# A change to a kernel

A Trainium2 kernel in raw Bass. Each change is traced through the code before it is run; then its result is given, and at the end why.

## The inputs

From the reference program:

~~~python
kernel_name = 'mk_flamingo_gated_d2_seqx_r4_04c359'
~~~

The reference program's inputs, by name, type and shape:

~~~text
x: float32 [16, 100, 256]
ctx_1024: float32 [16, 361, 256]
mask_Bx1x1xS2_ff0: float32 [16, 1, 1, 361]
g_xattn: float32 [2]
g_ffn: float32 [2]
L0_xattn_Wq: float32 [256, 1024]
L0_xattn_bq: float32 [1024]
L0_xattn_Wk: float32 [256, 1024]
L0_xattn_bk: float32 [1024]
L0_xattn_Wv: float32 [256, 1024]
L0_xattn_bv: float32 [1024]
L0_xattn_Wo: float32 [1024, 256]
L0_xattn_bo: float32 [256]
L0_xattn_ln_gamma: float32 [256]
L0_xattn_ln_beta: float32 [256]
L0_ffn_router_w: float32 [8, 256]
L0_ffn_router_b: float32 [8]
L0_ffn_lang_w: float32 [4, 256]
L0_ffn_lang_b: float32 [4]
L0_ffn_w1: float32 [8, 256, 1024]
L0_ffn_b1: float32 [8, 1024]
L0_ffn_w2: float32 [8, 1024, 256]
L0_ffn_b2: float32 [8, 256]
L1_xattn_Wq: float32 [256, 256]
L1_xattn_bq: float32 [256]
L1_xattn_Wk: float32 [256, 256]
L1_xattn_bk: float32 [256]
L1_xattn_Wv: float32 [256, 256]
L1_xattn_bv: float32 [256]
L1_xattn_Wo: float32 [256, 256]
L1_xattn_bo: float32 [256]
L1_ffn_gate_w: float32 [8, 256]
L1_ffn_up_w: float32 [8, 256, 256]
L1_ffn_up_b: float32 [8, 256]
L1_ffn_down_w: float32 [8, 256, 256]
L1_ffn_down_b: float32 [8, 256]
L1_ffn_sh_up_w: float32 [256, 256]
L1_ffn_sh_up_b: float32 [256]
L1_ffn_sh_down_w: float32 [256, 256]
L1_ffn_sh_down_b: float32 [256]
~~~

## The kernel

This version passes the check below. Parts that the changes do not touch are left out, as marked.

~~~python
from contextlib import ExitStack
import concourse.bass as bass
from concourse import mybir
F32 = mybir.dt.float32
F32R = mybir.dt.float32r
U32 = mybir.dt.uint32
ALU = mybir.AluOpType
ACT = mybir.ActivationFunctionType
AX = mybir.AxisListType
P = 128
B, S, D = 16, 100, 256
NTOK = B * S
SC = 361
H = 16
DC = D // P
# ... lines 16 to 22 left out
E = 8
HID0, HID1 = 1024, 256
HC0, HC1 = HID0 // P, HID1 // P
TC = 400
NTC = NTOK // TC
BPC = TC // S
LN_EPS = 1e-5
# ... lines 30 to 40 left out
def wait(eng, sem, value):
    if isinstance(value, int) and value <= 0:
        return
    eng.wait_ge(sem, value)
# ... lines 45 to 48 left out
    for sem, value in waits:
# ... lines 50 to 56 left out
def allocate_persistent(nc, ctx, t):
    def sb(name, shape, dt=F32):
        return ctx.enter_context(nc.sbuf_tensor(name, shape, dt))
    t.x = sb("x_rows", [S, B, D])
    t.xT = [sb(f"xnormT_{k}", [P, DC, NTOK], F32R) for k in ("hi", "lo")]
    t.ident = sb("identity", [P, P])
# ... lines 63 to 66 left out
    t.tanh_g = sb("tanh_g", [S, 4])
    t.minus_half = sb("minus_half", [S, B])
    t.mv0 = sb("mean_var0", [S, B, 2])
    t.rstd0 = sb("rstd0", [S, B])
    t.xn = sb("xnorm_rows", [S, D])
def prepare(nc, t, dram, inputs):
    with ExitStack() as ctx:
        def sem(name):
            return ctx.enter_context(nc.semaphore(name))
# ... lines 76 to 79 left out
        turned, high_ready, low_ready = sem("pre_turned"), sem("pre_high"), sem("pre_low")
        stats_ready, ident_ready = sem("pre_stats_ready"), sem("pre_ident_ready")
        weights_low, q_low = sem("pre_weights_low"), sem("pre_q_low")
        stats = ctx.enter_context(nc.sbuf_tensor("pre_stats", [S, B, 6], F32))
        var_eps = ctx.enter_context(nc.sbuf_tensor("pre_var_eps", [S, B], F32))
        xn = [ctx.enter_context(nc.sbuf_tensor(f"pre_xn{k}", [S, D], F32)) for k in range(4)]
        ps = [ctx.enter_context(nc.psum_tensor(f"pre_ps{k}", [P, DC, S], F32)) for k in range(4)]
# ... lines 87 to 90 left out
        def _(sp):
# ... lines 92 to 100 left out
            sp.wait_ge(inputs.rows_in, 64)
        @block.gpsimd
        def _(pool):
            pool.memset(t.ident[:], 0.0).then_inc(pool_own, 1)
            pool.memset(t.minus_half[:], -0.5).then_inc(pool_own, 1)
# ... lines 106 to 120 left out
        def _(act):
            act.wait_ge(g_in, 32)
            act.activation(t.tanh_g[:], t.gate_rows[:], ACT.Tanh).then_inc(act_own, 1)
# ... lines 124 to 131 left out
            for b in range(B):
# ... lines 133 to 136 left out
                act.wait_ge(turned, b + 1)
                act.copy(t.xT[0][:, :, b * S:(b + 1) * S], ps[b % 4][:]).then_inc(high_ready, 1)
        @block.vector
        def _(dve):
            for k in range(2):
                dve.wait_ge(x_in[k], 16)
                for b in range(k * HALF, (k + 1) * HALF):
                    dve.bn_stats(stats[:, b, :], t.x[:, b, :]).then_inc(dve_own, 1)
# ... lines 145 to 148 left out
            for b in range(B + 2):
# ... lines 150 to 152 left out
                if b < B:
                    if b >= 4:
                        dve.wait_ge(turned, b - 3)
                    dve.tensor_scalar(xn[b % 4][:], t.x[:, b, :], t.mv0[:, b, 0:1], t.rstd0[:, b:b + 1],
                                      ALU.subtract, ALU.mult).then_inc(xn_ready, 1)
                if b >= 2:
                    c = b - 2
                    dve.wait_ge(high_ready, c + 1)
                    cols = slice(c * S, (c + 1) * S)
                    dve.tensor_tensor(t.xT[1][:, :, cols], ps[c % 4][:], t.xT[0][:, :, cols].bitcast(F32),
                                      ALU.subtract).then_inc(low_ready, 1)
            inputs.split_low(dve, "q", q_low)
        @block.tensor
        def _(pe):
            pe.wait_ge(ident_ready, 1)
            for b in range(B):
# ... lines 169 to 173 left out
                ins.then_inc(turned, 1)
LAG_T, LAG_V = 2, 3
RING = 3
PAIRS = B // 2
class Job:
    def __init__(self, part, kind, batch, args, step):
        self.part, self.kind, self.batch, self.args, self.step = part, kind, batch, args, step
# ... lines 181 to 217 left out
    if odd and h in (1, 3):
# ... lines 219 to 222 left out
class Plan:
    def __init__(self, side_jobs, prologue, act_kinds, dve_kinds):
        self.kinds = {"act": act_kinds, "dve": dve_kinds}
        self.jobs, count = [], {"all": 0, "act": 0, "dve": 0}
        for part in PARTS:
            if part == "last":
                for key in count:
                    count[key] += (PAIRS - 3) * self.per[key]
            before = dict(count)
            for where, (kind, batch, args) in self._listed(part, side_jobs, prologue):
                job = Job(part, kind, batch, args, where)
                job.n, job.n_act, job.n_dve = count["all"], count["act"], count["dve"]
                count["all"] += 1
                count["act"] += kind in act_kinds
                count["dve"] += kind in dve_kinds
                self.jobs.append(job)
            if part == "middle":
                self.per = {key: count[key] - before[key] for key in count}
                assert self.per["all"] % RING == 0
# ... lines 242 to 258 left out
    def before(self, job, far=RING):
# ... lines 260 to 268 left out
class AttentionInputs:
    def __init__(self, nc, ctx, t, dram, layer):
        L0 = layer == 0
        n = f"a{layer}_"
        nch = CH0 if L0 else DC
        width = nch * P
        def sb(name, shape, dt=F32):
            return ctx.enter_context(nc.sbuf_tensor(n + name, shape, dt))
        def parts(name, shape):
            return [sb(f"{name}_{k}", shape, F32R) for k in ("hi", "lo")]
        def sem(name):
            return ctx.enter_context(nc.semaphore(n + name))
        self.nc, self.t, self.dram, self.n = nc, t, dram, n
        self.L0, self.nch, self.width, self.pre = L0, nch, width, f"L{layer}_xattn_"
        self.wq, self.wk, self.wv = (parts(w, [P, DC, width]) for w in ("wq", "wk", "wv"))
        self.wo = parts("wo", [P, nch, D])
        self.ctx_raw = sb("ctx_raw", [P, DC, SC])
        self.cT = [parts(f"ctxT{k}", [P, DC, CW]) for k in range(2)]
        self.bv_rows, self.bo_rows = sb("bv_rows", [S, width]), sb("bo_rows", [S, D])
        if L0:
            self.gamma, self.beta = sb("gamma_rows", [S, D]), sb("beta_rows", [S, D])
        self.w_in = {k: sem(f"w{k}_loaded") for k in "kqvo"}
        self.w_high, self.rows_in = sem("weights_high"), sem("rows_loaded")
        self.ctx_in, self.ctx_high, self.ctx_low = sem("ctx_loaded"), sem("ctx_high"), sem("ctx_low")
        self.scale = {"k": 1.0, "q": DK0 ** -0.5 if L0 else -(DK1 ** -0.5), "v": 1.0, "o": 1.0}
        self.parts = {"k": self.wk, "q": self.wq, "v": self.wv, "o": self.wo}
# ... lines 295 to 297 left out
    def load(self, sp):
# ... lines 299 to 305 left out
        sp.dma_start(self.bo_rows[:], self.dram[self.pre + "bo"].to_broadcast([S, D])).then_inc(self.rows_in, 16)
# ... lines 307 to 311 left out
    def split_context_high(self, act):
        act.wait_ge(self.ctx_in, 16)
        act.copy(self.cT[0][0][:, :, 0:SC], self.ctx_raw[:]).then_inc(self.ctx_high, 1)
    def split_context_low(self, pool):
        pool.wait_ge(self.ctx_high, 1)
        pool.tensor_tensor(self.cT[0][1][:, :, 0:SC], self.ctx_raw[:], self.cT[0][0][:, :, 0:SC].bitcast(F32),
                           ALU.subtract).then_inc(self.ctx_low, 1)
# ... lines 319 to 331 left out
def attention(nc, t, dram, layer, inputs):
# ... lines 333 to 349 left out
    with ExitStack() as ctx:
        def sb(name, shape, dt=F32):
            return ctx.enter_context(nc.sbuf_tensor(n + name, shape, dt))
        def ps(name):
            return ctx.enter_context(nc.psum_tensor(n + name, [P, 512], F32))
        def parts(name, shape):
            return [sb(f"{name}_{k}", shape, F32R) for k in ("hi", "lo")]
        def sem(name):
            return ctx.enter_context(nc.semaphore(n + name))
# ... lines 359 to 370 left out
        stats = sb("bn_stats", [S, 2, 6])
        mv = sb("mean_var", [S, 2, 2])
        var_eps = sb("var_eps", [S, 2])
        rstd = sb("rstd", [S, 2])
# ... lines 375 to 396 left out
        turned, av = sem("probs_turned"), sem("values_done")
# ... lines 398 to 423 left out
        def steps(name):
            if name == "prologue":
                return []
            return [(local, h) for local in range(1 if name == "tail" else 2) for h in range(H)]
# ... lines 428 to 441 left out
        def _(sp):
            def load_context(b):
                wait(sp, ctx_high, b)
                wait(sp, ctx_low, b)
# ... lines 446 to 448 left out
            def load_mask(b, k):
                wait(sp, mask_ready, b - 1)
# ... lines 451 to 462 left out
        def _(pe):
            def job(name, pair, j):
                b = 2 * pair + j.batch
                bank, old = r_ps[j.n % RING], plan.before(j)
# ... lines 467 to 483 left out
                elif j.kind == "Q":
                    c, half = j.args
                    m = 2 * S if half is None else S
                    cols = xcols(b + (half or 0), m)
# ... lines 488 to 509 left out
            def scores_of(name, pair, local, h):
# ... lines 511 to 519 left out
                wait(pe, exped if L0 else neg_max, g - 1)
# ... lines 521 to 528 left out
            def turn(name, pair, local, h):
# ... lines 530 to 536 left out
                ins.then_inc(turned, 1)
            def values(name, pair, local, h):
                pe.wait_ge(*copied_at(pair, local, h))
                if h % hpo == 0:
                    wait(pe, o_scaled, o_per * (2 * pair + local) + h // hpo)
# ... lines 542 to 565 left out
        def _(pool):
# ... lines 567 to 582 left out
            if L0:
                pool.tensor_scalar(gamma[:], gamma[:], t.tanh_g[:, 0:1], None, ALU.mult).then_inc(scaled, 1)
                pool.tensor_scalar(beta[:], beta[:], t.tanh_g[:, 0:1], None, ALU.mult).then_inc(scaled, 1)
                pool.wait_ge(scaled, 2)
            base = 0 if L0 else 3
            def split_low(b, k):
                pool.wait_ge(ctx_high, b + 1)
                pool.tensor_tensor(cT[k][1][:, :, 0:SC], ctx_raw[:], cT[k][0][:, :, 0:SC].bitcast(F32),
                                   ALU.subtract).then_inc(ctx_low, 1)
            def inverse_root(k, stats_sem, out_sem, b, links):
                wait_apart(pool, (stats_sem, b + 1))
                pool.tensor_scalar(var_eps[:, k:k + 1], mv[:, k, 1:2], LN_EPS, None, ALU.add).then_inc(pool_chain, 1)
                pool.wait_ge(pool_chain, links + 1)
                pool.tensor_tensor(rstd[:, k:k + 1], var_eps[:, k:k + 1], t.minus_half[:, 0:1],
                                   ALU.pow).then_inc(out_sem, 1)
            def add_bv(pair, local, half):
                cols = slice(half * 512, half * 512 + 512) if L0 else slice(0, width)
                pool.wait_ge(o_scaled, o_per * (2 * pair + local) + half + 1)
                pool.tensor_tensor(o_rows[:, cols], o_rows[:, cols], bv_rows[:, cols], ALU.add).then_inc(o_biased, 1)
            def mask_queries(pair, local):
                for c in range(nch):
                    pool.wait_ge(q_parts, nch * pair + c + 1)
                    wait(pool, scores, G(pair, local, 0) - H)
# ... lines 606 to 612 left out
            def enlarge_mask(b, k, loads):
                wait_apart(pool, (mask_in[k], 16 * loads), (neg_max, H * (b - 1)))
                pool.tensor_scalar(mask_big[k][:], mask_rows[k][:], 1e9, None, ALU.mult).then_inc(mask_ready, 1)
            def part(name, pair):
# ... lines 617 to 623 left out
                for local, h in steps(name):
# ... lines 625 to 628 left out
                    if L0 and h == 6 and p is not None:
                        pool.wait_ge(base_norm, p + 1)
                        pool.tensor_tensor(xn_bo[:], xn_bo[:], bo_rows[:], ALU.add).then_inc(base_ready, 1)
# ... lines 632 to 635 left out
                    if L0 and h == 11 and p is not None:
                        pool.wait_ge(z_ready, p + 1)
                        pool.tensor_tensor(z[:], z[:], gamma[:], ALU.mult).then_inc(pool_chain, 1)
                        pool.wait_ge(pool_chain, base + 4 * p + 2)
                        pool.tensor_tensor(z[:], z[:], beta[:], ALU.add).then_inc(pool_chain, 1)
                        pool.wait_ge(pool_chain, base + 4 * p + 3)
                        pool.tensor_tensor(brow(p), brow(p), z[:], ALU.add).then_inc(x_ready, 1)
# ... lines 643 to 655 left out
        def _(act):
            biases = {"K": t.bias[:, slice(*span(f"bk{layer}"))], "Q": t.bq0s if L0 else t.bq1s}
            def split_high(b, k):
# ... lines 659 to 661 left out
                act.copy(cT[k][0][:, :, 0:SC], ctx_raw[:]).then_inc(ctx_high, 1)
            def probabilities(name, pair, local, h):
                g = G(pair, local, h)
                act.wait_ge(neg_max, g + 1)
                wait(act, turned, g - 3)
# ... lines 667 to 673 left out
            def copy_turned(pair, local, h):
                g = G(pair, local, h)
                act.wait_ge(turned, g + 1)
                wait(act, av, g - 3)
                act.copy(pT[h % 4][:], t_ps[h % 2][0:KR, 0:KT * S].rearrange("k (t s) -> k t s", s=S))\
                   .then_inc(copied[1], 1)
            def read(name, pair, j):
# ... lines 681 to 683 left out
                bank = r_ps[j.n % RING]
# ... lines 685 to 689 left out
                elif j.kind == "Q":
# ... lines 691 to 693 left out
                    if not L0:
                        wait(act, q_parts, nch * (pair + int(j.batch == 2) - 1) + c + 1)
# ... lines 696 to 726 left out
        def _(dve):
# ... lines 728 to 732 left out
            def maximum(name, pair, local, h):
                g = G(pair, local, h)
                if L0:
                    dve.wait_ge(scores, g + 1)
                    wait(dve, exped, g - 3)
# ... lines 738 to 745 left out
            def copy_turned(pair, local, h):
                g = G(pair, local, h)
                dve.wait_ge(turned, g + 1)
                wait(dve, av, g - 3)
                dve.tensor_copy(pT[h % 4][:], t_ps[h % 2][0:KR, 0:KT * S].rearrange("k (t s) -> k t s", s=S))\
                   .then_inc(copied[0], 1)
            def scale_o(pair, local, half):
                m, b = hpo, 2 * pair + local
                dve.wait_ge(av, H * b + hpo * (half + 1))
                wait(dve, o_scaled, o_per * b + half)
# ... lines 756 to 760 left out
                dve.tensor_tensor(to, o[:, :, 0:dv], row_inv[:, 0:m, None].to_broadcast([S, m, dv]),
                                  ALU.mult).then_inc(o_scaled, 1)
            def read(name, pair, j):
                b = 2 * pair + j.batch
                bank = r_ps[j.n % RING]
                if j.kind == "Q" and not L0:
# ... lines 767 to 769 left out
                    wait(dve, q_masked, 2 * nch * (pair + int(j.batch == 2)))
                    dve.tensor_copy(q_part[0][:, c, :], q_flat[:, c, :]).then_inc(q_high, 1)
                    dve.wait_ge(q_high, k + 1)
                    dve.tensor_tensor(q_part[1][:, c, :], q_flat[:, c, :], q_part[0][:, c, :].bitcast(F32),
                                      ALU.subtract).then_inc(q_parts, 1)
# ... lines 775 to 800 left out
                elif j.kind == "OP":
# ... lines 802 to 806 left out
                    if not L0:
                        dve.scalar_tensor_tensor(out=brow(b), in0=y[:], scalar=t.tanh_g[:, 1:2], in1=brow(b),
                                                 op0=ALU.mult, op1=ALU.add).then_inc(x_ready, 1)
# ... lines 810 to 815 left out
            def mean_var(k, rows, b, at, out):
                link(dve.bn_stats(stats[:, k, :], rows), b, at)
                dve.bn_aggr(mv[:, k, :], stats[:, k, :]).then_inc(out, 1)
            def part(name, pair):
# ... lines 820 to 823 left out
                for local, h in steps(name):
# ... lines 825 to 832 left out
                    if p is not None:
# ... lines 834 to 848 left out
                        if h == 13:
                            dve.wait_ge(x_rstd, p + 1)
                            dve.tensor_scalar(t.xn[:], brow(p), mv[:, 1, 0:1], rstd[:, 1:2],
                                              ALU.subtract, ALU.mult).then_inc(xn_ready, 1)
# ... lines 853 to 855 left out
class Router:
    LAST = 8
    def __init__(self, nc, ctx, t, dram, layer, banks):
        def sb(name, shape, dt=F32):
            return ctx.enter_context(nc.sbuf_tensor(n + name, shape, dt))
        def sem(name):
            return ctx.enter_context(nc.semaphore(n + name))
        n = f"r{layer}_"
        self.t, self.dram, self.layer, self.banks = t, dram, layer, banks
        self.nr = nr = NR if layer == 0 else E
        self.w_raw = sb("w_raw", [P, DC, nr])
        self.w = [sb(f"w_{k}", [P, DC, nr], F32R) for k in ("hi", "lo")]
        self.bias = sb("bias_rows", [S, nr])
        self.logitT = sb("logitT", [nr, NTOK])
        self.logit = sb("logit", [S, B, nr])
        self.prob = sb("prob", [S, B, E])
        self.lang = sb("lang", [S, B, 4])
        self.mix = sb("mix", [S, B, 4])
        self.one = sb("one_per_token", [S, B])
        self.inv = sb("inverse", [S, B])
        self.top = sb("top8", [S, B, E])
        self.index = sb("index", [S, B, E], U32)
        self.index_f = sb("index_f", [S, B, 2])
        self.iota = sb("iota", [S, E])
        self.hit = [sb(f"hit{k}", [S, B, E]) for k in range(2)]
        self.gates = sb("gates", [S, B, E])
        self.w_in, self.w_split, self.chain = sem("w_loaded"), sem("w_split"), sem("dve_chain")
        self.logits_done, self.logits_read, self.logit_turned = (
            sem("logits_done"), sem("logits_read"), sem("logit_turned"))
        self.ask_exp, self.exp_done = sem("ask_exp"), sem("exp_done")
        self.gates_ready, self.gates_turned, self.gatesT_ready, self.gates_out = (
            sem("gates_ready"), sem("gates_turned"), sem("gatesT_ready"), sem("gates_stored"))
        self.links = 0
# ... lines 889 to 894 left out
    def store_gates(self, sp):
        sp.wait_ge(self.gatesT_ready, NTC)
# ... lines 897 to 907 left out
    def turn_logits(self, pe):
        pe.wait_ge(self.logits_read, NTC)
# ... lines 910 to 949 left out
    def softmax_start(self, dve, to, x, m):
        self.link(dve, dve.tensor_reduce(self.one[:], x, AX.X, ALU.max))
        dve.tensor_tensor(to, x, self.per_token(self.one, m), ALU.subtract).then_inc(self.ask_exp, 1)
# ... lines 953 to 960 left out
    def stage(self, dve, k):
        L0, logit, mix, lang, prob, top = self.layer == 0, self.logit, self.mix, self.lang, self.prob, self.top
        turned = self.banks[0][0:S, 0:B * self.nr].rearrange("s (b e) -> s b e", e=self.nr)
# ... lines 964 to 971 left out
        if L0 and k == 1:
            self.softmax_end(dve, lang[:], 4, 0)
            self.link(dve, dve.tensor_tensor(mix[:, :, 0:3], lang[:, :, 0:3], lang[:, :, 1:4], ALU.add))
            self.link(dve, dve.tensor_copy(mix[:, :, 3:4], lang[:, :, 3:4]))
        if k == 2:
            if L0:
                for e in range(0, E, 4):
                    ins = dve.scalar_tensor_tensor(out=logit[:, :, e:e + 4], in0=mix[:], scalar=0.1,
                                                   in1=logit[:, :, e:e + 4], op0=ALU.mult, op1=ALU.add)
                self.link(dve, ins)
            self.softmax_start(dve, prob[:], logit[:, :, 0:E], E)
        if k == 3:
            self.softmax_end(dve, prob[:], E, 1 if L0 else 0)
# ... lines 985 to 992 left out
        if k == 6:
            dve.tensor_copy(self.index_f[:], self.index[:, :, 0:2])
            self.link(dve, dve.tensor_tensor(self.one[:], top[:, :, 0], top[:, :, 1], ALU.add))
            if not L0:
                self.link(dve, dve.tensor_scalar(self.one[:], self.one[:], 1e-20, None, ALU.add))
            self.link(dve, dve.reciprocal(self.inv[:], self.one[:]))
        if k == 7:
            dve.tensor_tensor(top[:, :, 0:2], top[:, :, 0:2], self.per_token(self.inv, 2), ALU.mult)
            for i in range(2):
                ins = dve.tensor_tensor(self.hit[i][:], self.iota[:, None, :].to_broadcast([S, B, E]),
                                        self.per_token(self.index_f[:, :, i], E), ALU.is_equal)
            self.link(dve, ins)
        if k == 8:
            for i in range(2):
                ins = dve.tensor_tensor(self.hit[i][:], self.hit[i][:], self.per_token(top[:, :, i], E), ALU.mult)
# ... lines 1008 to 1014 stand in the diff
        def sb(name, shape, dt=F32):
            return ctx.enter_context(nc.sbuf_tensor(n + name, shape, dt))
        def ps(name):
            return ctx.enter_context(nc.psum_tensor(n + name, [P, 512], F32))
        def sem(name):
            return ctx.enter_context(nc.semaphore(n + name))
        w1 = [[sb(f"w1_{k}{p}", [P, DC, HID0], F32R) for p in ("hi", "lo")] for k in range(2)]
        w2 = [[sb(f"w2_{k}{p}", [P, HC0, D], F32R) for p in ("hi", "lo")] for k in range(2)]
        raw = [sb(f"w_raw{k}", [P, 1024]) for k in range(4)]
        b2 = sb("b2_rows", [E, D])
        gate = [sb(f"gate{k}", [P, NTOK]) for k in range(2)]
        h = [sb(f"hidden{k}", [P, TC]) for k in range(4)]
        h_parts = [[sb(f"hidden{k}{p}", [P, TC], F32R) for p in ("hi", "lo")] for k in range(4)]
        gated = [sb(f"gated{k}", [P, TC]) for k in range(DC)]
        h_ps = [ps(f"ps_hidden{k}") for k in range(2)]
        spare = [ps(f"ps_spare{k}") for k in range(2)]
        y_ps = [[ps(f"ps_y{k}{d}") for d in range(DC)] for k in range(2)]
        raw_in = [sem(f"raw_in{k}") for k in range(4)]
        w_high, w_low, b2_in = sem("w_high"), sem("w_low"), sem("b2_loaded")
        gate_in = [sem(f"gate_loaded{k}") for k in range(2)]
        init_done, init_read = sem("init_done"), sem("init_read")
        hidden, activated, high, split = sem("hidden_done"), sem("activated"), sem("hidden_high"), sem("hidden_split")
# ... lines 1037 to 1046 stand in the diff
                part("middle", i)
            part("last", E // 2 - 1)
            part("tail", E // 2)
        def steps(name):
            return [(e, c, k) for e in range(2) for c in range(NTC) for k in range(HC0)]
        def step_no(pair, e, c, k):
            return 2 * STEPS * pair + STEPS * e + HC0 * c + k
        @block.sync
        def _(sp):
            def load(e, k):
                wait(sp, w_low, 4 * e + k - 3)
                e_ = slice(e, e + 1) if isinstance(e, int) else bass.ds(e, 1)
# ... lines 1059 to 1061 left out
                else:
                    rows = slice((k - 2) * 4 * P, (k - 1) * 4 * P)
                    sp.dma_start(raw[k][:].rearrange("p (c d) -> p c d", d=D),
                                 dram["L0_ffn_w2"][e_, rows, :].rearrange("a (c p) d -> p (a c) d", p=P))\
                        .then_inc(raw_in[k], 16)
            def load_gate(e, slot):
                wait(sp, y_read, NTC * (e - 1))
# ... lines 1069 to 1079 left out
            with sp.Fori(1, E // 2) as i:
# ... lines 1081 to 1086 left out
        def raw_piece(k):
            return raw[k][:] if k < 2 else raw[k][:].rearrange("p (c d) -> p c d", d=D)
        @block.gpsimd
        def _(pool):
            def low(e, slot, k):
                pool.wait_ge(w_high, 4 * e + k + 1)
                to = w_piece(slot, k)
                pool.tensor_tensor(to[1], raw_piece(k), to[0].bitcast(F32), ALU.subtract).then_inc(w_low, 1)
            def add_up(name, pair, e, c):
                m = NTC * (2 * pair + e) + c
                if name == "first" and m < NTC:
                    pool.wait_ge(init_read, DC * (m + 1))
                for d in range(DC):
                    pool.wait_ge(y_read, m + 1)
                    acc = t.accT[:, d, c * TC:(c + 1) * TC]
                    ins = pool.tensor_tensor(acc, acc, gated[d][:], ALU.add)
                ins.then_inc(summed, 1)
            for k in range(4):
                low(0, 0, k)
            def part(name, pair):
                for e, c in ((e, c) for e in range(2) for c in range(NTC)):
                    if name == "tail":
                        if (e, c) == (0, 0):
                            add_up(name, pair, -1, NTC - 1)
                        continue
                    if not (name == "first" and e == 0 and c == 0):
# ... lines 1113 to 1118 stand in the diff
            def high_of(e, slot, k):
                act.wait_ge(raw_in[k], 16 * (e + 1))
                wait(act, y_done, STEPS * (e - 1))
                act.copy(w_piece(slot, k)[0], raw_piece(k)).then_inc(w_high, 1)
# ... lines 1123 to 1129 stand in the diff
                    b = t.bias[:, at:at + 1] if isinstance(at, int) else t.bias[:, bass.ds(at, 1)]
                    act.activation(h[k % 4][:], h_ps[k % 2][:, 0:TC], ACT.Gelu, bias=b).then_inc(activated, 1)
                    if k == 5 and not (name == "last" and e == 1):
                        high_of(2 * pair + e + 1, 1 - e, c)
                    if name == "first" and s in EXP_AT:
                        router.exponents(act, EXP_AT[s])
                    if name == "first" and s - 1 in INIT_AT:
                        c = INIT_AT[s - 1]
                        act.wait_ge(init_done, c + 1)
                        for d in range(DC):
                            ins = act.copy(t.accT[:, d, c * TC:(c + 1) * TC], spare[d][:, 0:TC])
                            ins.then_inc(init_read, 1)
            walk(act, part)
        @block.vector
# ... lines 1144 to 1149 stand in the diff
                dve.wait_ge(gate_in[e % 2], 16 * (pair + 1 + e // 2))
                wait(dve, summed, m)
                for d in range(DC):
                    ins = dve.tensor_tensor(gated[d][:], y_ps[c % 2][d][:, 0:TC],
                                            gate[e % 2][:, c * TC:(c + 1) * TC], ALU.mult)
                ins.then_inc(y_read, 1)
            def part(name, pair):
                for e, c, k in steps(name):
# ... lines 1158 to 1163 stand in the diff
                        router.copy_gates(dve, COPY_AT[s])
                    dve.wait_ge(activated, s + 1)
                    wait(dve, y_done, s - 3)
                    dve.tensor_copy(h_parts[k % 4][0][:], h[k % 4][:]).then_inc(high, 1)
                    dve.wait_ge(high, s + 1)
                    dve.tensor_tensor(h_parts[k % 4][1][:], h[k % 4][:], h_parts[k % 4][0][:].bitcast(F32),
                                      ALU.subtract).then_inc(split, 1)
                    if k == 2 and not (name == "first" and e == 0 and c <= 1):
                        read_y(pair, e if c else e - 1, (c - 1) % NTC)
                    if name == "first" and (e, c, k) == (0, 2, 0):
# ... lines 1174 to 1179 stand in the diff
            router.logits(pe)
            router.turn_logits(pe)
            def start_sums(c):
                if c == 0:
                    pe.wait_ge(b2_in, 16)
                    pe.wait_ge(router.gatesT_ready, NTC)
                wait(pe, init_read, DC * c)
                for d in range(DC):
                    ins = pe.matmul(spare[d][:, 0:TC], b2[:, d * P:(d + 1) * P],
                                    t.gatesT[:, c * TC:(c + 1) * TC], start=True, stop=True)
                ins.then_inc(init_done, 1)
            def hidden_of(pair, e, c, k):
# ... lines 1192 to 1194 left out
                wait(pe, activated, s - 1)
                for d in range(DC):
                    ins = three_pass(pe, h_ps[k % 2][:, 0:TC], [x[:, d, k * P:(k + 1) * P] for x in w1[e]],
                                     [x[:, d, c * TC:(c + 1) * TC] for x in t.xT], d == 0, d == DC - 1)
                ins.then_inc(hidden, 1)
            def output_of(pair, e, c, k):
                s = step_no(pair, e, c, k)
                m = NTC * (2 * pair + e) + c
                pe.wait_ge(split, s + 1)
                if k == 0:
                    wait(pe, y_read, m - 1)
                for d in range(DC):
                    ins = three_pass(pe, y_ps[c % 2][d][:, 0:TC], [x[:, k, d * P:(d + 1) * P] for x in w2[e % 2]],
                                     [x[:] for x in h_parts[k % 4]], k == 0, k == HC0 - 1)
                ins.then_inc(y_done, 1)
            def part(name, pair):
                for e, c, k in steps(name):
# ... lines 1212 to 1217 stand in the diff
                    output_of(pair, back // STEPS, back % STEPS // HC0, back % HC0)
                    if name == "first" and s in TURN_AT:
                        router.turn_gates(pe, TURN_AT[s])
# ... lines 1221 to 1241 stand in the diff
        @block.sync
        def _(sp):
            inputs.load(sp)
# ... lines 1245 to 1303 stand in the diff
        @block.scalar
        def _(act):
# ... lines 1306 to 1314 stand in the diff
    W = DC * HID1 + HC1 * D
    n = "e1_"
    with ExitStack() as ctx:
        def sb(name, shape, dt=F32):
            return ctx.enter_context(nc.sbuf_tensor(n + name, shape, dt))
        def ps(name):
            return ctx.enter_context(nc.psum_tensor(n + name, [P, 512], F32))
        def sem(name):
            return ctx.enter_context(nc.semaphore(n + name))
        w = [sb(f"w_{p}", [P, NE, W], F32R) for p in ("hi", "lo")]
        raw = [sb(f"w_raw{k}", [P, W]) for k in range(2)]
        b2 = sb("b2_rows", [E, D])
        gate = [sb(f"gate{k}", [P, E, TC]) for k in range(2)]
# ... lines 1328 to 1332 left out
        y_ps = [[ps(f"ps_y{k}{d}") for d in range(DC)] for k in range(2)]
# ... lines 1334 to 1337 left out
        hidden, activated, gated, high, split = (
            sem("hidden_done"), sem("activated"), sem("gated"), sem("hidden_high"), sem("hidden_split"))
        y_done, y_read, turned, x_done, stored = (
            sem("y_done"), sem("y_read"), sem("turned"), sem("x_done"), sem("stored"))
        router = Router(nc, ctx, t, dram, 1, h_ps)
        with nc.Block() as block:
            @block.sync
            def _(sp):
                def load(e):
# ... lines 1347 to 1349 left out
                    a = dram["L1_ffn_up_w"][e] if e < E else dram["L1_ffn_sh_up_w"]
# ... lines 1351 to 1361 left out
            def _(pool):
                for e in range(NE):
                    pool.wait_ge(w_high, e + 1)
                    pool.tensor_tensor(w[1][:, e, :], raw[e % 2][:], w[0][:, e, :].bitcast(F32),
                                       ALU.subtract).then_inc(w_low, 1)
            @block.scalar
            def _(act):
                def high_of(e):
                    act.wait_ge(raw_in[e % 2], 32 * (e // 2 + 1))
                    act.copy(w[0][:, e, :], raw[e % 2][:]).then_inc(w_high, 1)
# ... lines 1372 to 1397 left out
        steps = [(e, k) for e in range(NE) for k in range(HC1)]
        @block.sync
        def _(sp):
            def load_gates(c):
                wait(sp, gated, E * HC1 * (c - 1))
# ... lines 1403 to 1406 left out
            for b in range(B):
                sp.wait_ge(x_done, b + 1)
# ... lines 1409 to 1411 left out
        def _(act):
            def read_y(c):
                act.wait_ge(y_done, STEPS * (c + 1))
                wait(act, turned, BPC * c)
# ... lines 1416 to 1420 left out
            def part(name, c):
                for e, k in steps if name != "tail" else ():
                    s = STEPS * c + HC1 * e + k
                    act.wait_ge(hidden, s + 1)
                    wait(act, split, s - 2)
# ... lines 1426 to 1434 left out
        def _(dve):
            def finish(b):
                dve.wait_ge(turned, b + 1)
                dve.scalar_tensor_tensor(out=t.x[:, b, :], in0=o_ps[0:S, 0:D], scalar=t.tanh_g[:, 3:4],
                                         in1=t.x[:, b, :], op0=ALU.mult, op1=ALU.add).then_inc(x_done, 1)
            def part(name, c):
                for e, k in steps if name != "tail" else ():
                    s = STEPS * c + HC1 * e + k
                    dve.wait_ge(activated, s + 1)
                    wait(dve, y_done, s - 2)
                    src = h[s % 3]
                    if e < E:
# ... lines 1447 to 1449 left out
                        dve.tensor_tensor(src[:], h[s % 3][:], gate[c % 2][:, e, :], ALU.mult).then_inc(gated, 1)
                        dve.wait_ge(gated, E * HC1 * c + HC1 * e + k + 1)
                    dve.tensor_copy(h_parts[s % 3][0][:], src[:]).then_inc(high, 1)
                    dve.wait_ge(high, s + 1)
                    dve.tensor_tensor(h_parts[s % 3][1][:], src[:], h_parts[s % 3][0][:].bitcast(F32),
                                      ALU.subtract).then_inc(split, 1)
# ... lines 1456 to 1462 left out
        def _(pe):
            pe.wait_ge(b2_in, 16)
            def hidden_of(c, e, k):
                s = STEPS * c + HC1 * e + k
                wait(pe, activated, s - 2)
# ... lines 1468 to 1471 left out
            def output_of(c, e, k):
                s = STEPS * c + HC1 * e + k
                if e == 0 and k == 0:
                    wait(pe, y_read, c - 1)
                    for d in range(DC):
                        pe.matmul(y_ps[c % 2][d][:, 0:TC], b2[:, d * P:(d + 1) * P],
                                  t.gatesT[:, c * TC:(c + 1) * TC], start=True, stop=False)
                pe.wait_ge(split, s + 1)
                for d in range(DC):
                    ins = three_pass(pe, y_ps[c % 2][d][:, 0:TC], [x[:, e, k, d * P:(d + 1) * P] for x in down],
                                     [x[:] for x in h_parts[s % 3]], False, (e, k) == (NE - 1, HC1 - 1))
                ins.then_inc(y_done, 1)
            def turn(b):
                c, j = b // BPC, b % BPC
                pe.wait_ge(y_read, c + 1)
                wait(pe, x_done, b)
                for d in range(DC):
                    ins = pe.transpose(o_ps[0:S, d * P:(d + 1) * P], yT[:, d, j * S:(j + 1) * S], t.ident[:])
                ins.then_inc(turned, 1)
            def part(name, c):
                for e, k in steps:
                    at = HC1 * e + k
                    if name != "tail":
                        hidden_of(c, e, k)
                    back = at - LAG_Y
                    if not (name == "first" and back < 0 or name == "tail" and back >= 0):
                        output_of(c + back // STEPS, back % STEPS // HC1, back % HC1)
                    if name not in ("first", "tail") and at in OUT_STEPS:
                        turn(BPC * (c - 1) + OUT_STEPS.index(at))
                if name == "tail":
                    for j in range(BPC):
                        turn(BPC * (c - 1) + j)
            walk(pe, part)
def flamingo_layers(nc, dram, out):
    t = Core()
    with ExitStack() as persistent:
        allocate_persistent(nc, persistent, t)
        with ExitStack() as ctx:
            inputs = AttentionInputs(nc, ctx, t, dram, 0)
            prepare(nc, t, dram, inputs)
# ... lines 1512 to 1522 stand in the diff
            experts1(nc, t, dram, out)
_PLAIN = ["x", "g_xattn", "g_ffn"] + [f"L{l}_xattn_W{k}" for l in range(2) for k in "qkvo"] + [
    "L0_ffn_w1", "L0_ffn_w2", "L0_ffn_b2", "L1_ffn_up_w", "L1_ffn_down_w", "L1_ffn_down_b",
    "L1_ffn_sh_up_w", "L1_ffn_sh_down_w"]
_ROWS = ["L0_xattn_bv", "L0_xattn_bo", "L0_xattn_ln_gamma", "L0_xattn_ln_beta", "L1_xattn_bv", "L1_xattn_bo"]
def kernel(**inputs):
    import numpy as _np
    import concourse.bacc as _bacc
    from concourse import mybir as _mybir
    from concourse.bass_utils import run_bass_kernel_spmd as _run
    a = {k: _np.asarray(v) for k, v in inputs.items()}
# ... lines 1534 to 1545 left out
    arrays, dram = {}, {}
    for name, v in sent.items():
        v = _np.ascontiguousarray(v)
        arrays[f"in_{name}_dram"] = v
        dram[name] = nc.dram_tensor(f"in_{name}_dram", v.shape, _mybir.dt.from_np(v.dtype), kind="ExternalInput").ap()
    dram["gates"] = nc.dram_tensor("gates_scratch", (E, NTOK), _mybir.dt.float32, kind="Internal").ap()
    out = nc.dram_tensor("out_0_dram", (B, S, D), _mybir.dt.float32, kind="ExternalOutput").ap()
# ... lines 1553 to 1555 left out
~~~

## The check

Each version is built for the chip and then run in the instruction-level simulator with its race detector on. The run must end, and the outputs must be finite and agree with the reference within bounds. A version can fail by a data race, a semaphore race, a deadlock, NaN or inf, wrong values, a read of memory that it has not written, or a refusal by the build. The simulator fills memory that was never written with NaN and refuses most reads of bytes that still belong to an earlier tile. The race detector takes semaphore waits and drains, with what follows from them, as order. Queue order serves between TensorE's matmuls and transposes, except in the row-tile case below; on another engine it does not order a compute instruction's write after an earlier compute instruction's read, whatever the distance. It also counts as data races, when nothing orders them, two engines on one PSUM bank and 32-partition quadrant, reads included; two matmuls from different row tiles of one tiling mode into one bank and quadrant; and two Pool instructions in which different Q7 cores both read or both write the same 16 partitions, the cores being counted from each operand's start partition. A wait on an engine's compute instruction covers its earlier compute instructions. Most reads of SBUF or PSUM bytes last written under another tensor's name are refused, padding included.

## Change 1, to the kernel above

~~~diff
--- before.py
+++ after.py
@@ -1008,7 +1008,7 @@
             self.link(dve, ins)
             dve.tensor_tensor(self.gates[:], self.hit[0][:], self.hit[1][:], ALU.add).then_inc(self.gates_ready, 1)
 LAG_Y = 2
-def experts0(nc, t, dram):
+def experts0(nc, t, dram, closing):
     STEPS = NTC * HC0
     n = "e0_"
     with ExitStack() as ctx:
@@ -1037,10 +1037,18 @@
         y_done, y_read, summed = sem("y_done"), sem("y_read"), sem("summed")
         router = Router(nc, ctx, t, dram, 0, spare)
         block = ctx.enter_context(nc.Block())
+        closing.use(spare[0:1], spare[1:2])
         STAGE_AT = {0: 0, 2: 1, 3: 2, 5: 3, 6: 4, 7: 5, 8: 6, 9: 7, 10: 8}
         EXP_AT = {1: 0, 4: 1}
         TURN_AT, COPY_AT = {11: (0, 1), 12: (2, 3)}, {12: (0, 1), 13: (2, 3)}
         INIT_AT = {14 + c: c for c in range(NTC)}
+        def closed_at(name, s, k):
+            if name == "last" and s >= STEPS or name == "tail":
+                s += STEPS if name == "tail" else 0
+                b, odd = divmod(s - STEPS - 12 - k, 2)
+                if odd == 0 and 0 <= b < N_CLOSED:
+                    return b
+            return None
         def walk(eng, part):
             part("first", 0)
             with eng.Fori(1, E // 2 - 1) as i:
@@ -1113,6 +1121,14 @@
                         add_up(name, pair, e if c else e - 1, (c - 1) % NTC)
                     if not (name == "last" and e == 1):
                         low(2 * pair + e + 1, 1 - e, c)
+                        continue
+                    for k in range(HC0):
+                        if (b := closed_at(name, STEPS + HC0 * c + k, 1)) is not None:
+                            closing.root(pool, b)
+                if name == "tail":
+                    for s in range(HC0):
+                        if (b := closed_at(name, s, 1)) is not None:
+                            closing.root(pool, b)
             walk(pool, part)
         @block.scalar
         def _(act):
@@ -1123,7 +1139,11 @@
             for k in range(4):
                 high_of(0, 0, k)
             def part(name, pair):
-                for e, c, k in steps(name) if name != "tail" else ():
+                for e, c, k in steps(name):
+                    if (b := closed_at(name, STEPS * e + HC0 * c + k, 4)) is not None:
+                        closing.high(act, b)
+                    if name == "tail":
+                        continue
                     s = step_no(pair, e, c, k)
                     wait_apart(act, (hidden, s + 1), (split, s - 3))
                     at = (2 * pair + e) * HC0 + k
@@ -1144,6 +1164,13 @@
         def _(dve):
             router.split_weights(dve)
             router.copy_logits(dve)
+            def close(name, s):
+                if (b := closed_at(name, s, 4)) is not None:
+                    closing.low(dve, b)
+                if (b := closed_at(name, s, 2)) is not None:
+                    closing.norm(dve, b)
+                if (b := closed_at(name, s, 1)) is not None:
+                    closing.add_to_x(dve, b)
             def read_y(pair, e, c):
                 m = NTC * (2 * pair + e) + c
                 dve.wait_ge(y_done, HC0 * (m + 1))
@@ -1158,6 +1185,7 @@
                     if name == "tail":
                         if (e, c, k) == (0, 0, 0):
                             read_y(pair, -1, NTC - 1)
+                        close(name, STEPS * e + HC0 * c + k)
                         continue
                     s = step_no(pair, e, c, k)
                     if name == "first" and s in COPY_AT:
@@ -1174,6 +1202,7 @@
                         read_y(pair, 0, 0)
                     if name == "first" and s in STAGE_AT:
                         router.stage(dve, STAGE_AT[s])
+                    close(name, STEPS * e + HC0 * c + k)
             walk(dve, part)
         @block.tensor
         def _(pe):
@@ -1212,6 +1241,11 @@
                     s = STEPS * e + HC0 * c + k
                     if name != "tail":
                         hidden_of(pair, e, c, k)
+                    if (b := closed_at(name, s, 0)) is not None:
+                        pe.wait_ge(summed, NTC * (E - 1) + b // BPC + 1)
+                        closing.turn_y(pe, b)
+                    if (b := closed_at(name, s, 3)) is not None:
+                        closing.turn_x(pe, b)
                     back = STEPS * e + HC0 * c + k - LAG_Y
                     if name == "first" and back < 0 or name == "tail" and back >= 0:
                         continue
@@ -1221,21 +1255,80 @@
                     if name == "first" and s in INIT_AT:
                         start_sums(INIT_AT[s])
             walk(pe, part)
-def close_layer0(nc, t, inputs):
+class Closing:
+    def __init__(self, nc, ctx, t):
+        n = "c_"
+        def sb(name, shape):
+            return ctx.enter_context(nc.sbuf_tensor(n + name, shape, F32))
+        def sem(name):
+            return ctx.enter_context(nc.semaphore(n + name))
+        self.t = t
+        self.stats = [sb(f"stats{k}", [S, 6]) for k in range(2)]
+        self.mv = [sb(f"mean_var{k}", [S, 2]) for k in range(4)]
+        self.var_eps, self.rstd = sb("var_eps", [S, 4]), sb("rstd", [S, 4])
+        self.xn = [sb(f"xnorm{k}", [S, D]) for k in range(2)]
+        self.y_turned, self.x_done, self.stats_done = sem("y_turned"), sem("x_done"), sem("stats_done")
+        self.mv_done, self.eps_done, self.root_done = sem("mv_done"), sem("eps_done"), sem("root_done")
+        self.xn_done, self.x_turned, self.high_done, self.low_done = (
+            sem("xn_done"), sem("x_turned"), sem("high_done"), sem("low_done"))
+    def use(self, y_banks, x_banks):
+        self.y_banks, self.x_banks = y_banks, x_banks
+    def turn_y(self, pe, i):
+        m = len(self.y_banks)
+        wait(pe, self.x_done, i - m + 1)
+        for d in range(DC):
+            ins = pe.transpose(self.y_banks[i % m][0:S, d * P:(d + 1) * P],
+                               self.t.accT[:, d, i * S:(i + 1) * S], self.t.ident[:])
+        ins.then_inc(self.y_turned, 1)
+    def add_to_x(self, dve, i):
+        t = self.t
+        dve.wait_ge(self.y_turned, i + 1)
+        dve.scalar_tensor_tensor(out=t.x[:, i, :], in0=self.y_banks[i % len(self.y_banks)][0:S, 0:D],
+                                 scalar=t.tanh_g[:, 2:3], in1=t.x[:, i, :],
+                                 op0=ALU.mult, op1=ALU.add).then_inc(self.x_done, 1)
+        dve.wait_ge(self.x_done, i + 1)
+        dve.bn_stats(self.stats[i % 2][:], t.x[:, i, :]).then_inc(self.stats_done, 1)
+        dve.wait_ge(self.stats_done, i + 1)
+        wait(dve, self.xn_done, i - 3)
+        dve.bn_aggr(self.mv[i % 4][:], self.stats[i % 2][:]).then_inc(self.mv_done, 1)
+    def root(self, pool, i):
+        k = i % 4
+        pool.wait_ge(self.mv_done, i + 1)
+        pool.tensor_scalar(self.var_eps[:, k:k + 1], self.mv[k][:, 1:2], LN_EPS, None, ALU.add)\
+            .then_inc(self.eps_done, 1)
+        pool.wait_ge(self.eps_done, i + 1)
+        pool.tensor_tensor(self.rstd[:, k:k + 1], self.var_eps[:, k:k + 1], self.t.minus_half[:, 0:1],
+                           ALU.pow).then_inc(self.root_done, 1)
+    def norm(self, dve, i):
+        dve.wait_ge(self.root_done, i + 1)
+        wait(dve, self.x_turned, i - 1)
+        dve.tensor_scalar(self.xn[i % 2][:], self.t.x[:, i, :], self.mv[i % 4][:, 0:1],
+                          self.rstd[:, i % 4:i % 4 + 1], ALU.subtract, ALU.mult).then_inc(self.xn_done, 1)
+    def turn_x(self, pe, i):
+        m = len(self.x_banks)
+        pe.wait_ge(self.xn_done, i + 1)
+        wait(pe, self.low_done, i - m + 1)
+        for d in range(DC):
+            ins = pe.transpose(self.x_banks[i % m][:, d * S:(d + 1) * S], self.xn[i % 2][:, d * P:(d + 1) * P],
+                               self.t.ident[0:S, 0:S])
+        ins.then_inc(self.x_turned, 1)
+    def turned(self, i):
+        bank = self.x_banks[i % len(self.x_banks)]
+        return bank[:, 0:DC * S].rearrange("p (c s) -> p c s", s=S)
+    def high(self, act, i):
+        act.wait_ge(self.x_turned, i + 1)
+        act.copy(self.t.xT[0][:, :, i * S:(i + 1) * S], self.turned(i)).then_inc(self.high_done, 1)
+    def low(self, dve, i):
+        cols = slice(i * S, (i + 1) * S)
+        dve.wait_ge(self.high_done, i + 1)
+        dve.tensor_tensor(self.t.xT[1][:, :, cols], self.turned(i), self.t.xT[0][:, :, cols].bitcast(F32),
+                          ALU.subtract).then_inc(self.low_done, 1)
+N_CLOSED = 10
+def close_layer0(nc, t, closing, inputs):
     with ExitStack() as ctx:
-        def sem(name):
-            return ctx.enter_context(nc.semaphore("c_" + name))
-        stats = [ctx.enter_context(nc.sbuf_tensor(f"c_stats{k}", [S, 6], F32)) for k in range(2)]
-        mv = [ctx.enter_context(nc.sbuf_tensor(f"c_mv{k}", [S, 2], F32)) for k in range(4)]
-        var_eps = ctx.enter_context(nc.sbuf_tensor("c_var_eps", [S, 4], F32))
-        rstd = ctx.enter_context(nc.sbuf_tensor("c_rstd", [S, 4], F32))
-        xn = [ctx.enter_context(nc.sbuf_tensor(f"c_xn{k}", [S, D], F32)) for k in range(2)]
-        y_ps = [ctx.enter_context(nc.psum_tensor(f"c_ps_y{k}", [S, D], F32)) for k in range(3)]
-        x_ps = [ctx.enter_context(nc.psum_tensor(f"c_ps_x{k}", [P, DC, S], F32)) for k in range(3)]
-        y_turned, x_done, stats_done = sem("y_turned"), sem("x_done"), sem("stats_done")
-        mv_done, eps_done, root_done, xn_done = sem("mv_done"), sem("eps_done"), sem("root_done"), sem("xn_done")
-        x_turned, high_done, low_done = sem("x_turned"), sem("high_done"), sem("low_done")
-        weights_low, q_low = sem("weights_low"), sem("q_low")
+        banks = [ctx.enter_context(nc.psum_tensor(f"c_ps{k}", [P, 512], F32)) for k in range(6)]
+        closing.use(banks[0:3], banks[3:6])
+        weights_low, q_low = (ctx.enter_context(nc.semaphore(k)) for k in ("c_weights_low", "c_q_low"))
         inputs.stage(ctx)
         block = ctx.enter_context(nc.Block())
         L2, L3 = 2, 3
@@ -1245,59 +1338,25 @@
             sp.wait_ge(inputs.rows_in, 32)
         @block.tensor
         def _(pe):
-            for b in range(B + L2):
+            for b in range(N_CLOSED, B + L2):
                 if b < B:
-                    if b >= 3:
-                        pe.wait_ge(x_done, b - 2)
-                    for d in range(DC):
-                        ins = pe.transpose(y_ps[b % 3][:, d * P:(d + 1) * P], t.accT[:, d, b * S:(b + 1) * S],
-                                           t.ident[:])
-                    ins.then_inc(y_turned, 1)
-                if b >= L2:
-                    c = b - L2
-                    pe.wait_ge(xn_done, c + 1)
-                    if c >= 3:
-                        pe.wait_ge(low_done, c - 2)
-                    for d in range(DC):
-                        ins = pe.transpose(x_ps[c % 3][:, d, :], xn[c % 2][:, d * P:(d + 1) * P],
-                                           t.ident[0:S, 0:S])
-                    ins.then_inc(x_turned, 1)
+                    closing.turn_y(pe, b)
+                if b - L2 >= N_CLOSED:
+                    closing.turn_x(pe, b - L2)
         @block.vector
         def _(dve):
-            for b in range(B + L3):
+            for b in range(N_CLOSED, B + L3):
                 if b < B:
-                    dve.wait_ge(y_turned, b + 1)
-                    dve.scalar_tensor_tensor(out=t.x[:, b, :], in0=y_ps[b % 3][:], scalar=t.tanh_g[:, 2:3],
-                                             in1=t.x[:, b, :], op0=ALU.mult, op1=ALU.add).then_inc(x_done, 1)
-                    dve.wait_ge(x_done, b + 1)
-                    dve.bn_stats(stats[b % 2][:], t.x[:, b, :]).then_inc(stats_done, 1)
-                    dve.wait_ge(stats_done, b + 1)
-                    if b >= 4:
-                        dve.wait_ge(xn_done, b - 3)
-                    dve.bn_aggr(mv[b % 4][:], stats[b % 2][:]).then_inc(mv_done, 1)
-                if 1 <= b <= B:
-                    c = b - 1
-                    dve.wait_ge(root_done, c + 1)
-                    if c >= 2:
-                        dve.wait_ge(x_turned, c - 1)
-                    dve.tensor_scalar(xn[c % 2][:], t.x[:, c, :], mv[c % 4][:, 0:1], rstd[:, c % 4:c % 4 + 1],
-                                      ALU.subtract, ALU.mult).then_inc(xn_done, 1)
-                if b >= L3:
-                    c = b - L3
-                    cols = slice(c * S, (c + 1) * S)
-                    dve.wait_ge(high_done, c + 1)
-                    dve.tensor_tensor(t.xT[1][:, :, cols], x_ps[c % 3][:], t.xT[0][:, :, cols].bitcast(F32),
-                                      ALU.subtract).then_inc(low_done, 1)
+                    closing.add_to_x(dve, b)
+                if N_CLOSED <= b - 1 < B:
+                    closing.norm(dve, b - 1)
+                if b - L3 >= N_CLOSED:
+                    closing.low(dve, b - L3)
             inputs.split_low(dve, "q", q_low)
         @block.gpsimd
         def _(pool):
-            for b in range(B):
-                k = b % 4
-                pool.wait_ge(mv_done, b + 1)
-                pool.tensor_scalar(var_eps[:, k:k + 1], mv[k][:, 1:2], LN_EPS, None, ALU.add).then_inc(eps_done, 1)
-                pool.wait_ge(eps_done, b + 1)
-                pool.tensor_tensor(rstd[:, k:k + 1], var_eps[:, k:k + 1], t.minus_half[:, 0:1],
-                                   ALU.pow).then_inc(root_done, 1)
+            for b in range(N_CLOSED, B):
+                closing.root(pool, b)
             inputs.split_context_low(pool)
             for k in "kvo":
                 inputs.split_low(pool, k, weights_low)
@@ -1306,9 +1365,8 @@
             inputs.split_context_high(act)
             for k in "kqvo":
                 inputs.split_high(act, k)
-            for b in range(B):
-                act.wait_ge(x_turned, b + 1)
-                act.copy(t.xT[0][:, :, b * S:(b + 1) * S], x_ps[b % 3][:]).then_inc(high_done, 1)
+            for b in range(N_CLOSED, B):
+                closing.high(act, b)
 def experts1(nc, t, dram, out):
     NE = E + 1
     STEPS = NE * HC1
@@ -1512,11 +1570,12 @@
             attention(nc, t, dram, 0, inputs)
         with ExitStack() as ctx:
             t.accT = ctx.enter_context(nc.sbuf_tensor("accT", [P, DC, NTOK], F32))
+            closing = Closing(nc, ctx, t)
             with ExitStack() as gates:
                 t.gatesT = gates.enter_context(nc.sbuf_tensor("gatesT0", [E, NTOK], F32))
-                experts0(nc, t, dram)
+                experts0(nc, t, dram, closing)
             inputs = AttentionInputs(nc, ctx, t, dram, 1)
-            close_layer0(nc, t, inputs)
+            close_layer0(nc, t, closing, inputs)
             attention(nc, t, dram, 1, inputs)
         with ExitStack() as ctx:
             t.gatesT = ctx.enter_context(nc.sbuf_tensor("gatesT1", [E, NTOK], F32))
~~~

### Trace

1. Hunks in order.
 - `experts0` gains `closing`.
 - `closing.use(spare[0:1], spare[1:2])` makes banks spare[0] and spare[1] the y and x banks, one each. `closed_at` maps a step to a batch.
 - Pool adds `closing.root` in "last" (e = 1) and in "tail".
 - ACT now walks every step in "tail" and adds `closing.high`.
 - DVE adds `close`, holding low, norm and add_to_x, in every part.
 - PE adds `turn_y` and `turn_x`.
 - `Closing` holds stats (2), mv (4), var_eps, rstd, xn (2) and ten semaphores.
 - `close_layer0` now runs batches 10 to 15 on six banks.
 - `Closing` is created beside accT, outside the experts0 scope.

2. Constants: NTOK = 1600, TC = 400, NTC = 4, BPC = 4, HC0 = 8, STEPS = 32, E = 8. `steps` returns all 64 triples whatever the part name. The walk is first(0), middle 1 and 2, last(3), tail(4).

3. Schedule in "last", where s runs 32 to 63 for e = 1. Let f = s - 32. `closed_at` gives b when f = 12 + 2b + k.
 - turn_y(b), k = 0: f = 12 to 30, batches 0 to 9.
 - add_to_x and root, k = 1: f = 13 to 31, batches 0 to 9.
 - norm, k = 2: f = 14 to 30 for batches 0 to 8; batch 9 needs f = 32.
 - turn_x, k = 3: f = 15 to 31 for batches 0 to 8; batch 9 needs f = 33.
 - high and low, k = 4: batches 0 to 7; batches 8 and 9 need f = 32 and 34.
 So only norm(9), turn_x(9), and high and low of batches 8 and 9 are left for the tail.

4. Does "last" wait in a circle? turn_y(0) at f = 12 waits `summed` >= 29, which Pool's add_up for expert 7, c = 0, gives at its c = 1 pass, ahead of root(0). That add_up needs y_read 29, done by DVE at f = 10, which needs outputs PE finishes at f = 9. turn_y(4) at f = 20 waits 30; Pool first passes root(0) and root(1), whose add_to_x stand at f = 13 and 15. turn_y(8) at f = 28 waits 31; Pool passes root(2) to root(5), which need turn_y(5) at f = 22. Nothing points forward, so no cycle.

5. Does high(b) overwrite xT columns that PE still reads for expert 7? high(0) writes columns 0 to 99 of chunk 0, last read by hidden_of at f = 7. It waits x_turned from turn_x(0) at f = 15, and a wait on a PE instruction covers the earlier ones. Batch 4 (chunk 1, last read f = 15) has turn_x at 23; batch 8 (chunk 2, last read f = 23) has turn_x at 31. Closed by `act.wait_ge(self.x_turned, i + 1)`.

6. Ring slots in "last". turn_y(i) with m = 1 waits x_done >= i, so spare[0] is read before it is rewritten. turn_x(i) waits low_done >= i, and low follows high through high_done, so spare[1] is covered. norm(i) waits x_turned >= i - 1 for the two xn slots. The mv slot is guarded by `wait(dve, self.xn_done, i - 3)`, and rstd follows through mv_done. The earlier router and init uses of spare end before: add_up in "first" waits init_read, and turn_y waits on Pool through summed. Closed.

7. Operands: PE transposes read SBUF accT and xn and write F32 PSUM; add_to_x has one PSUM input; Pool touches only SBUF. In a bank, 256 or 200 fp32 columns fit within 512. spare columns are written by the transpose before they are read. SBUF growth is about 2.2 KiB per partition; the total for layer 1 attention cannot be formed, since its allocations are left out.

8. Now the tail. `s += STEPS if name == "tail" else 0`, then `divmod(s - STEPS - 12 - k, 2)`. Question: does tail s = 0 continue at f = 32? With s = 0 the value becomes 32 and f = 0, not 32. So tail s = 0 to 31 gives f = 0 to 31 again, and only tail s = 32 to 63 gives f = 32 to 63. Check: closed_at("last", 44, 0) = 0 and closed_at("tail", 12, 0) = 0. Batch 0 matches twice.

9. Are those tail calls reached? On PE the closed_at tests stand before `if name == "first" and back < 0 or name == "tail" and back >= 0: continue`, for every one of the 64 steps. On DVE, `close(name, STEPS * e + HC0 * c + k)` precedes `continue` in "tail". On ACT, `closing.high` precedes its `continue`. So turn_y(0..9), add_to_x(0..9), norm(0..8), turn_x(0..8), and high and low (0..7) are issued a second time, before the leftover stages at s = 32 to 34. Pool scans only s = 0 to 7, where f - 13 is negative, so it repeats nothing.

10. Do the repeats block? Their thresholds use the same i: y_turned >= 1 with the count already 10, root_done >= 1 with 10, low_done >= 8 with at least 8 from the first pass. All are met by first-pass increments. The leftover norm(9) needs root_done 10, present after root(9); turn_x(9) waits xn_done >= 10 and low_done >= 9, also reached. No deadlock, but the repeats are left unguarded.

11. First repeat on PE: tail s = 12, turn_y(0), writes spare[0]. Its waits are `summed` >= 29, long met, and `wait(pe, self.x_done, i - m + 1)` with value 0, which returns at once. The last reader of spare[0] is DVE add_to_x(9) at "last" s = 63. What PE knows by then:
 - turn_y(9) waited x_done >= 9, covering add_to_x(8) only.
 - turn_x(8) waited xn_done >= 9, from norm(8) at f = 30, before add_to_x(9) at f = 31.
 - the tail's output_of calls for back = -2 and -1 wait split for steps 62 and 63 of "last"; in the DVE loop, split of step 63 stands before `close` of that step.
 None covers add_to_x(9). DVE's own wait there is y_turned >= 10, met by turn_y(9). So PE writes spare[0], partitions 0 to 99, while nothing orders DVE's read of the same bank and quadrants. It is a bytewise race and also a bank conflict; the Trainium skill's PSUM page says that the hardware does not arbitrate a TensorE write against a VectorE read in one bank and quadrant.

12. More follow. Repeated turn_y(1) to turn_y(9) wait x_done 1 to 9, all met, so PE overwrites spare[0] with no reader in step. The repeated turn_x(0) has no low_done wait and writes spare[1], where batch 8 still awaits its high and low at tail s = 32. Repeated add_to_x adds gated y into t.x twice, so values would be wrong even if everything were serialised.

13. close_layer0 afterwards: counts run past i, so its guards are loose as well. These come later in the run.

14. Ranking: the unordered PE write of spare[0] at tail s = 12 against DVE's add_to_x(9) is missing an order on every schedule and is met first. Doubled additions to x come only with the output comparison, after the run. No build limit or cycle is met earlier. The forecast is a data race on the spare[0] bank.

Verdict before the run: it fails with a data race (chance of passing: 3 in 100).

### Result

The version failed with a data race.

~~~text
PsumBankConflict: PSUM bank conflict (core 0): Activation READ(e0_ps_spare1) and the earlier DVE READ(e0_ps_spare1) both use PSUM bank 3, partitions 0-31, and nothing orders them: the earlier instruction is DVE instruction #1706 and engine Activation is only synchronized with DVE instructions through #1701.
Prior Instruction I-8331 : DVE TensorTensor wait:S[c_high_done]>=8 out=[dt.float32r@xnormT_lo_set+700:[[3200, 128], [1600, 2], [1, 100]]] in=[dt.float32@e0_ps_spare1_set:[[512, 128], [1, 200]], dt.float32@xnormT_hi_set+700:[[3200, 128], [1600, 2], [1, 100]]] op=AluOpType.subtract  update:S[c_low_done]++1
Current Instruction I-6848 : ACT TensorCopy wait:S[c_x_turned]>=1 out=[dt.float32r@xnormT_hi_set:[[3200, 128], [1600, 2], [1, 100]]] in=[dt.float32@e0_ps_spare1_set:[[512, 128], [1, 200]]]  update:S[c_high_done]++1
~~~

## Trying a fix

Steps 8 and 9 found it: `closed_at` restarts the tail at f = 0. Prior I-8331, waiting `c_high_done` >= 8, is `low(7)` from "last"; current I-6848, waiting `c_x_turned` >= 1, is the tail's repeated `high(0)`. Both read `e0_ps_spare1`. The tail offset must be 2 * STEPS.

~~~diff
--- before.py
+++ after.py
@@ -1045,5 +1045,5 @@
         def closed_at(name, s, k):
             if name == "last" and s >= STEPS or name == "tail":
-                s += STEPS if name == "tail" else 0
+                s += 2 * STEPS if name == "tail" else 0
                 b, odd = divmod(s - STEPS - 12 - k, 2)
                 if odd == 0 and 0 <= b < N_CLOSED:
@@ -1184,7 +1184,7 @@
                 for e, c, k in steps(name):
                     if name == "tail":
+                        close(name, STEPS * e + HC0 * c + k)
                         if (e, c, k) == (0, 0, 0):
                             read_y(pair, -1, NTC - 1)
-                        close(name, STEPS * e + HC0 * c + k)
                         continue
                     s = step_no(pair, e, c, k)
~~~

Tail s = 0 becomes f = 32, leaving only batches 8 and 9. That alone would deadlock: `turn_x(9)` at s = 1 precedes the last `output_of`, while `read_y` precedes `low(8)` and `norm(9)`. Putting `close` first breaks the circle; its producers finish in "last" or at ACT's tail s = 0. `turn_x(9)` still waits for both. The remaining risk is layer 1 space in left-out allocations, or a fault in `close_layer0`. Chance of passing: 88 in 100.

The patched version passed the check.

The run confirms the two hunks together; neither was tested alone, and the patched version was not run on a chip. The patch cures the fault: each batch is closed once, and batches 0 to 9 are still closed within `experts0`. It gives up `read_y` going ahead of `low(8)` and `norm(9)` on DVE. By the code, issuing the tail's last `output_of` before `turn_x(9)` on PE would break the circle too. The layer 1 space, which the forecast left open, did not stop the run.

## Why change 1 failed

A wait for at least i + 1 orders a stage after its producer only while each batch passes once; a second pass meets a threshold already reached. Before the change, `close_layer0` ran every batch once in its own block.

The hidden second fault follows another rule: in-order engines must not each place the other's producer behind their own wait.

A chip would go wrong too: reads of one bank and quadrant by two engines that coincide collide and return wrong data, and the repeated `add_to_x` adds to x a second time.

The trace in hindsight. Steps 8 and 9 decided it: the tail repeats the batches of "last", and ACT's `closing.high` is among the repeats. The cause was reached, but not the reported pair.

Step 14 is false in "is met first": the run reported ACT's repeated `high(0)` against DVE's `low(7)` on spare[1], not PE's write of spare[0] against `add_to_x(9)`. Step 12 lists one clash on spare[1], PE's repeated `turn_x(0)` over batch 8, but omits this one.

The spare[0] race of step 11 follows from the code but was not run to a report. The patched version has neither it nor the double addition of step 12, since no batch repeats. The result does not test the loose guards of step 13; the patched version has no excess counts. Step 7 left its space total open for want of left-out lines. Steps 4 and 6 also took the left-out lines of `hidden_of`, the loads and the router to add no cycle and no later use of spare; the patched version keeps those lines.

To carry over. When pipelined work spills from one loop part into the next, evaluate the step-to-item mapping at the first step of the tail and check that it continues the previous part. Then test every engine's repeated call, since a threshold that the first pass has reached orders the repeat only after that increment, and after nothing later. After correcting the mapping, trace the tail again for waits in a circle, because the stages now stand at other steps.
